# A change to a kernel

A Trainium2 kernel in raw Bass. Each change is traced through the code before it is run; then its result is given, and at the end why.

## The inputs

The reference program's inputs, by name, type and shape:

~~~text
x: float32 [6250, 96]
src: int32 [200000]
dst: int32 [200000]
edge_attr_96: float32 [200000, 96]
L0_gnn_W: float32 [96, 96]
L0_gnn_att_src: float32 [96]
L0_gnn_att_dst: float32 [96]
L0_gnn_bias: float32 [96]
L1_gnn_W_pre: float32 [96, 96]
L1_gnn_b_pre: float32 [96]
L1_gnn_W1: float32 [96, 96]
L1_gnn_b1: float32 [96]
L1_gnn_W2: float32 [96, 96]
L1_gnn_b2: float32 [96]
~~~

## The kernel

This version passes the check below.

~~~python
from contextlib import ExitStack
import concourse.bass as bass
from concourse import mybir
FP32 = mybir.dt.float32
INT32 = mybir.dt.int32
ALU = mybir.AluOpType
ACT = mybir.ActivationFunctionType
AX = mybir.AxisListType
P = 128
TILES = 8
SLOTS = 5
RING = 3
WIN = 72
FAR = 2.0 ** 50
NEG = -1e30
SLOPE = 0.2
EPS = 1e-5
CB = 4
def gnn(nc, x, src, dst, edge_attr, w0, att_src, att_dst, bias0, w_pre, b_pre, w1, b1, w2, b2, out):
    N, D = x.shape
    E = src.shape[0]
    GE = P * TILES
    GROUPS = -(-E // GE)
    ROUNDS = (GROUPS - 1) // SLOTS
    LAST = GROUPS - 1
    LAST_P = (E - LAST * GE) // TILES
    assert LAST == ROUNDS * SLOTS and LAST_P * TILES == E - LAST * GE
    D1 = D + 1
    D2 = D + 2
    CN = CB * P
    CHUNKS = -(-N // CN)
    LAST_N = N - (CHUNKS - 1) * CN
    assert LAST_N <= P and CHUNKS % RING == 1
    FULL = N // P
    NP = CHUNKS * CN
    assert NP >= N + WIN
    TG = GROUPS // 2
    assert GROUPS == 2 * TG and TG <= P
    MAXW = -(-(N - 1) // WIN)
    BITS = N.bit_length()
    ctx = ExitStack()
    with ctx:
        def sb(name, shape, dt=FP32):
            return ctx.enter_context(nc.sbuf_tensor(name, shape, dt))
        def sem(name):
            return ctx.enter_context(nc.semaphore(name))
        def sems(name, n):
            return [sem(f"{name}{i}") for i in range(n)]
        table0 = nc.dram_tensor("table0", (N, D2), FP32, kind="Internal").ap()
        table1 = nc.dram_tensor("table1", (N, D), FP32, kind="Internal").ap()
        iota = sb("iota", [P, NP], mybir.dt.int16)
        adst = sb("adst", [P, NP])
        peak = sb("peak", [P, NP])
        acc = sb("acc", [D1, NP])
        x1 = sb("x1", [P, NP // P, D])
        src_i = sb("src_i", [P, SLOTS, TILES], INT32)
        dst_i = sb("dst_i", [P, SLOTS, TILES], INT32)
        rows = sb("rows", [P, SLOTS, TILES * D2])
        attr = sb("attr", [P, SLOTS, TILES * D])
        onehot = sb("onehot", [P, SLOTS, TILES * WIN])
        other = sb("other", [P, TILES * WIN])
        score = sb("score", [P, TILES * WIN])
        top = sb("top", [P, WIN])
        top_col = sb("top_col", [WIN, 1])
        top_diag = sb("top_diag", [WIN, WIN])
        cand = sb("cand", [P, WIN])
        newp = sb("newp", [P, WIN])
        drop = sb("drop", [D1, WIN])
        fade = sb("fade", [D1, SLOTS, WIN])
        fade_x = sb("fade_x", [D1, WIN])
        onehot_x = sb("onehot_x", [P, TILES * WIN])
        no_node = sb("no_node", [P, TILES], INT32)
        far_dst = sb("far_dst", [P, SLOTS, TILES])
        ident = sb("ident", [P, P])
        ones = sb("ones", [P, P])
        zeros = sb("zeros", [P, P])
        w0x = sb("w0x", [D1, D2])
        w0t = sb("w0t", [D, D])
        att = sb("att", [D, 2])
        w0att = sb("w0att", [D, 2])
        w0dst = sb("w0dst", [D, P])
        w0both = sb("w0both", [D, P])
        turn_b = sb("turn_b", [D1, D1])
        w_prex = sb("w_prex", [D1, D])
        w1s = sb("w1s", [D, D])
        w2s = sb("w2s", [D, D])
        b1s = sb("b1s", [D, 1])
        b2s = sb("b2s", [D, 1])
        xs = sb("xs", [P, RING, CB * D])
        colw = sb("colw", [D1, RING, CN])
        colv = sb("colv", [D1, RING, CN])
        zcol = sb("zcol", [P, RING, CN])
        rowt = sb("rowt", [P, RING, CB * D2])
        rowu = sb("rowu", [P, RING, CB * D])
        den = sb("den", [P, RING, CB])
        rden = sb("rden", [P, RING, CB])
        bst = sb("bst", [P, CB, 6])
        mv = sb("mv", [P, RING, 2 * CB])
        var = sb("var", [P, RING, CB])
        rstd = sb("rstd", [P, RING, CB])
        newton = sb("newton", [P, CB])
        dsts = attr[0:TG, :, :].rearrange("p s n -> p (s n)")[:, 0:2 * GE].bitcast(INT32)\
            .rearrange("p (k e) -> p k e", k=2)
        low = sb("low", [TG, 2])
        high = sb("high", [TG, 2])
        steps_i = sb("steps_i", [TG, MAXW], INT32)
        more = sb("more", [TG, 2, MAXW])
        extra = sb("extra", [TG, 2])
        line = sb("line", [1, 2, GROUPS])
        upto = sb("upto", [1, GROUPS])
        run = sb("run", [1, GROUPS])
        win_tab = sb("win_tab", [1, 3, GROUPS], INT32)
        flat = onehot[0:1, :, :].rearrange("p s n -> p (s n)")
        flat_n = (CHUNKS - 1) * GROUPS
        begun = flat[:, 0:flat_n].rearrange("p (c g) -> p c g", g=GROUPS)
        ready = flat[:, flat_n:flat_n + (ROUNDS + 1) * (CHUNKS - 1)].rearrange("p (r c) -> p r c", c=CHUNKS - 1)
        since = sb("since", [1, CHUNKS - 1])
        ready_n = sb("ready_n", [1, ROUNDS + 1])
        due_tab = sb("due_tab", [1, 2, ROUNDS + 1], INT32)
        bank = [ctx.enter_context(nc.psum_tensor(f"bank{i}", [P, 512], FP32)) for i in range(8)]
        s_xa = sem("s_xa")
        s_xb = sem("s_xb")
        s_w0 = sem("s_w0")
        s_w = sem("s_w")
        s_turn = sem("s_turn")
        s_bias = sem("s_bias")
        s_dsts = sem("s_dsts")
        s_const = sem("s_const")
        s_fill = sem("s_fill")
        s_prep = sem("s_prep")
        s_prepc = sem("s_prepc")
        s_line = sem("s_line")
        s_tab0 = sem("s_tab0")
        s_tab = sem("s_tab")
        s_mark = sem("s_mark")
        s_v = sem("s_v")
        a_x = sem("a_x")
        a_t = sem("a_t")
        a_tc = sem("a_tc")
        a_row = sem("a_row")
        a_rowc = sem("a_rowc")
        a_keep = sem("a_keep")
        a_st = sems("a_st", RING)
        a_free = sem("a_free")
        a_h = sem("a_h")
        a_hc = sem("a_hc")
        a_col = sem("a_col")
        a_colc = sem("a_colc")
        a_peak = sem("a_peak")
        m_col = sem("m_col")
        m_t = sem("m_t")
        m_rden = sem("m_rden")
        m_th = sem("m_th")
        m_var = sem("m_var")
        m_dev = sem("m_dev")
        m_x1 = sem("m_x1")
        m_x1t = sem("m_x1t")
        m_colw = sem("m_colw")
        m_kc = sem("m_kc")
        m_kept = sem("m_kept")
        m_h = sem("m_h")
        m_g = sem("m_g")
        m_st = sem("m_st")
        m_v = sem("m_v")
        f_go = sem("f_go")
        f_y1 = sem("f_y1")
        f_g1 = sem("f_g1")
        f_y2 = sem("f_y2")
        f_g2 = sem("f_g2")
        f_s = sem("f_s")
        f_t = sem("f_t")
        f_var = sem("f_var")
        f_dev = sem("f_dev")
        f_o = sem("f_o")
        f_st = sem("f_st")
        f_v = sem("f_v")
        class Edge:
            def __init__(self, n):
                self.src = sems(f"e{n}_src", SLOTS)
                self.dst = sems(f"e{n}_dst", SLOTS)
                self.attr = sems(f"e{n}_attr", SLOTS)
                self.rows = sems(f"e{n}_rows", SLOTS)
                self.go = sem(f"e{n}_go")
                self.free = sem(f"e{n}_free")
                self.pad = sem(f"e{n}_pad")
                self.acc = sem(f"e{n}_acc")
                self.v = sem(f"e{n}_v")
        class Top:
            def __init__(self, n):
                self.top = sem(f"{n}_top")
                self.topt = sem(f"{n}_topt")
                self.away = sem(f"{n}_away")
                self.diag = sem(f"{n}_diag")
                self.topb = sem(f"{n}_topb")
                self.score = sem(f"{n}_score")
                self.w = sem(f"{n}_w")
        e0, e1 = Edge(0), Edge(1)
        t0, tx = Top("t0"), Top("tx")
        x0_acc, x1_acc = sem("x0_acc"), sem("x1_acc")
        x0_v, x1_v = sem("x0_v"), sem("x1_v")
        e0_far = sem("e0_far")
        e1_hot, e1_msg, x1_hot = sem("e1_hot"), sem("e1_msg"), sem("x1_hot")
        p_top, px_top = bank[0][0:WIN, 0:P], bank[3][0:WIN, 0:P]
        p_topb, px_topb = bank[1][:, 0:WIN], bank[4][:, 0:WIN]
        p_acc0, px_acc0 = bank[2][0:D1, 0:WIN], bank[5][0:D1, 0:WIN]
        p_node, p_node2 = bank[6], bank[7]
        p_acc1, px_acc1 = [bank[i][0:D, 0:WIN] for i in range(SLOTS)], bank[5][0:D, 0:WIN]
        assert SLOTS <= 5
        def by_tile(t):
            return t.rearrange("p (j n) -> p j n", j=TILES)
        def rows0(u):
            return rows[:, u, :].rearrange("p (j d) -> p j d", j=TILES)
        def rows1(u):
            return rows[:, u, 0:TILES * D].rearrange("p (j d) -> p j d", j=TILES)
        def over_tiles(t):
            return t[:, None, :].broadcast_to([P, TILES, WIN])
        def over_window(t):
            return t[:, :, None].broadcast_to([P, TILES, WIN])
        def by_block(t, w=D):
            return t[:, 0:CB * w].rearrange("p (b d) -> p b d", d=w)
        def columns(c):
            return bass.ds(c * CN, CN)
        def groups(eng, body, after_round=None):
            with eng.Fori(0, ROUNDS) as it:
                for u in range(SLOTS):
                    body(it * SLOTS + u, it, u)
                if after_round:
                    after_round(it)
            return body(LAST, ROUNDS, 0)
        chunk_regs = {}
        def due(eng, k, body):
            n = eng.value_load(due_tab[0:1, 0, bass.ds(k, 1)], min_val=0, max_val=CHUNKS - 1)
            with eng.If(n > 0):
                first = eng.value_load(due_tab[0:1, 1, bass.ds(k, 1)], min_val=0, max_val=CHUNKS - 2)
                if eng not in chunk_regs:
                    chunk_regs[eng] = eng.alloc_register("chunk")
                chunk_reg = chunk_regs[eng]
                eng.reg_mov(chunk_reg, first)
                with eng.Fori(0, n):
                    body(eng.snap(chunk_reg, min_val=0, max_val=CHUNKS - 2))
                    eng.reg_add(chunk_reg, chunk_reg, 1)
        def rest(eng, body):
            due(eng, ROUNDS, body)
            body(CHUNKS - 1, 1)
        def nodes(c, blocks):
            return bass.ds(c * CN, blocks * P)
        def chunks(eng, *stages, enter=None):
            most = max(lead for lead, _ in stages)
            rounds = (CHUNKS - most) // RING
            def peeled(t):
                for lead, body in stages:
                    if 0 <= t + lead < CHUNKS:
                        body(t + lead, (t + lead) % RING)
            for t in range(-most, 0):
                peeled(t)
            if enter:
                enter()
            with eng.Fori(0, rounds) as it:
                for u in range(RING):
                    for lead, body in stages:
                        body(it * RING + (u + lead), (u + lead) % RING)
            for t in range(rounds * RING, CHUNKS):
                peeled(t)
        class Steps:
            def __init__(self, eng, s, base, most):
                self.eng, self.s, self.base, self.n, self.most = eng, s, base, 0, most
            def step(self, ins):
                self.n += 1
                assert self.n <= self.most
                ins.then_inc(self.s, 1)
            def wait(self, n=None):
                self.eng.wait_ge(self.s, self.base + (n or self.n))
            def link(self, ins):
                self.step(ins)
                self.wait()
            def done(self):
                assert self.n == self.most
        block = ctx.enter_context(nc.Block())
        @block.sync
        def _(sp):
            part = 2 * CB
            sp.dma_start(w0x[0:D, 0:D], w0).then_inc(s_w0, 16)
            sp.dma_start(att[:, 0:1], att_src.rearrange("(d a) -> d a", a=1)).then_inc(s_w0, 16)
            sp.dma_start(att[:, 1:2], att_dst.rearrange("(d a) -> d a", a=1)).then_inc(s_w0, 16)
            sp.dma_start(x1[:, 0:part, :], x[0:part * P, :].rearrange("(b p) d -> p b d", p=P)).then_inc(s_xa, 16)
            sp.wait_ge(s_fill, 1)
            sp.dma_start(x1[:, part:FULL, :], x[part * P:FULL * P, :].rearrange("(b p) d -> p b d", p=P))\
                .then_inc(s_xb, 16)
            sp.dma_start(x1[0:N - FULL * P, FULL, :], x[FULL * P:N, :]).then_inc(s_xb, 16)
            sp.dma_start(w_prex[0:D, :], w_pre).then_inc(s_w, 16)
            sp.dma_start(w_prex[D:D1, :], b_pre.rearrange("(a d) -> a d", a=1)).then_inc(s_w, 16)
            sp.dma_start(w1s[:, :], w1).then_inc(s_w, 16)
            sp.dma_start(w2s[:, :], w2).then_inc(s_w, 16)
            sp.dma_start(b1s[:, :], b1.rearrange("(d a) -> d a", a=1)).then_inc(s_w, 16)
            sp.dma_start(b2s[:, :], b2.rearrange("(d a) -> d a", a=1)).then_inc(s_w, 16)
            sp.wait_ge(s_turn, 1)
            sp.dma_start(turn_b[D:D1, 0:D], bias0.rearrange("(a d) -> a d", a=1)).then_inc(s_bias, 16)
            def store_table():
                sp.sem_inc(a_free, RING)
                with sp.Fori(0, CHUNKS // RING) as it:
                    for u in range(RING):
                        c = it * RING + u
                        sp.wait_ge(a_rowc, c + 1)
                        sp.dma_start(table0[bass.ds(c * CN, CN), :].rearrange("(b p) d -> p b d", p=P),
                                     by_block(rowt[:, u, :], D2)).then_inc(a_st[u], 16)
                        sp.wait_ge(a_st[u], 16 * (it + 1))
                        sp.sem_inc(a_free, 1)
                sp.wait_ge(a_rowc, CHUNKS)
                sp.dma_start(table0[(CHUNKS - 1) * CN:N, :], rowt[0:LAST_N, 0, 0:D2]).then_inc(a_st[0], 16)
                sp.wait_ge(a_st[0], 16 * (CHUNKS // RING + 1))
            def load_edges(e, attrs):
                def body(g, it, u):
                    n = LAST_P * TILES if g is LAST else GE
                    m = n // TILES
                    sp.wait_ge(e.free, g + 1)
                    sp.dma_start(src_i[0:m, u, :], src[bass.ds(g * GE, n)].rearrange("(p j) -> p j", j=TILES))\
                        .then_inc(e.src[u], 16)
                    if g is LAST:
                        sp.dma_start(dst_i[:, u, :], no_node[:, :]).then_inc(e.pad, 16)
                        sp.wait_ge(e.pad, 16)
                    sp.dma_start(dst_i[0:m, u, :], dst[bass.ds(g * GE, n)].rearrange("(p j) -> p j", j=TILES))\
                        .then_inc(e.dst[u], 16)
                    if attrs:
                        sp.dma_start(attr[0:m, u, :],
                                     edge_attr[bass.ds(g * GE, n), :].rearrange("(p j) d -> p (j d)", j=TILES))\
                            .then_inc(e.attr[u], 16)
                return body
            store_table()
            groups(sp, load_edges(e0, False))
            sp.wait_ge(e0.free, GROUPS + SLOTS)
            groups(sp, load_edges(e1, True))
        @block.gpsimd
        def _(pool):
            pool.memset(ident[:, :], 0.0).then_inc(s_const, 1)
            pool.wait_ge(s_const, 1)
            pool.affine_select(out=ident[:, :], in_=ident[:, :], compare_op=ALU.not_equal, fill=1.0,
                               base=0, pattern=[[-1, P]], channel_multiplier=1).then_inc(s_const, 1)
            pool.iota(steps_i[:, :], pattern=[[WIN, MAXW]], base=WIN, channel_multiplier=0).then_inc(s_const, 1)
            pool.iota(iota[:, :], pattern=[[1, NP]], base=0, channel_multiplier=0).then_inc(s_const, 1)
            def gather(e, table, width):
                def body(g, it, u):
                    pool.wait_ge(e.src[u], 16 * (it + 1))
                    pool.sem_inc(e.go, 1)
                    for j in range(TILES):
                        pool.indirect_dma_start(rows[:, u, j * width:(j + 1) * width], None, table,
                                                bass.IndirectOffsetOnAxis(ap=src_i[:, u, j:j + 1], axis=0))\
                            .then_inc(e.rows[u], 16)
                return body
            pool.wait_ge(a_st[0], 16 * (CHUNKS // RING + 1))
            for u in range(1, RING):
                pool.wait_ge(a_st[u], 16 * (CHUNKS // RING))
            groups(pool, gather(e0, table0, D2))
            pool.wait_ge(m_st, 16 * CHUNKS)
            groups(pool, gather(e1, table1, D))
        @block.scalar
        def _(act):
            act.dma_start(dsts[:, 0, :], dst[0:TG * GE].rearrange("(p e) -> p e", e=GE)).then_inc(s_dsts, 16)
            act.dma_start(dsts[0:TG - 1, 1, :], dst[TG * GE:LAST * GE].rearrange("(p e) -> p e", e=GE))\
                .then_inc(s_dsts, 16)
            tail = E - LAST * GE
            rep = 64
            assert (GE - tail) % rep == 0 and tail >= rep
            act.dma_start(dsts[TG - 1:TG, 1, 0:tail], dst[LAST * GE:E].rearrange("(p e) -> p e", p=1))\
                .then_inc(s_dsts, 16)
            act.dma_start(dsts[TG - 1:TG, 1, tail:GE].rearrange("p (a b) -> p a b", b=rep),
                          dst[E - rep:E].rearrange("(p a b) -> p a b", p=1, a=1)
                          .broadcast_to([1, (GE - tail) // rep, rep])).then_inc(s_dsts, 16)
            def turned(c, u):
                act.wait_ge(a_t, c + 1)
                act.activation(colw[0:D, u, :], bank[u][0:D, :], ACT.Copy).then_inc(a_tc, 1)
            def back_copied(c, u):
                act.wait_ge(a_h, c + 1)
                act.activation(acc[:, columns(c)], bank[3 + u][0:D1, :], ACT.Copy).then_inc(a_hc, 1)
            def columns0(c, u):
                act.wait_ge(a_col, c + 1)
                act.activation(adst[:, columns(c)], bank[u][:, :], ACT.Copy)
                act.activation(zcol[:, u, :], bank[3 + u][:, :], ACT.Copy, scale=SLOPE).then_inc(a_colc, 1)
            act.wait_ge(s_fill, 2)
            chunks(act, (2, turned), (0, back_copied))
            chunks(act, (0, columns0))
            def away(g, it, u):
                first = act.value_load(win_tab[0:1, 0, bass.ds(g, 1)], min_val=0, max_val=(MAXW + 1) << BITS)
                act.reg_alu(act_lo, first, (1 << BITS) - 1, ALU.bitwise_and)
                lo = act.snap(act_lo, min_val=0, max_val=N - 1)
                act.wait_ge(e0.dst[u], 16 * (it + 1))
                act.activation(far_dst[:, u, :], dst_i[:, u, :], ACT.Copy, scale=-FAR).then_inc(e0_far, 1)
                act.wait_ge(e0_far, g + 1)
                for j in range(TILES):
                    last = act.activation(by_tile(onehot[:, u, :])[:, j, :], iota[:, bass.ds(lo, WIN)], ACT.Square,
                                          scale=FAR, bias=far_dst[:, u, j:j + 1])
                last.then_inc(t0.away, 1)
            act_lo = act.alloc_register("window")
            def weights(g, it, u):
                if g is not LAST:
                    away(g + 1, it + (u + 1) // SLOTS, (u + 1) % SLOTS)
                act.wait_ge(t0.score, g + 1)
                act.activation(fade[:, u, :], drop[:, :], ACT.Exp)
                act.activation(onehot[:, u, :], score[:, :], ACT.Exp).then_inc(t0.w, 1)
                further = act.value_load(win_tab[0:1, 1, bass.ds(g, 1)], min_val=0, max_val=MAXW)
                with act.If(further > 0):
                    before = act.value_load(win_tab[0:1, 2, bass.ds(g, 1)], min_val=0, max_val=GROUPS * MAXW)
                    with act.Fori(0, further) as k:
                        act.wait_ge(tx.score, before + k + 1)
                        act.activation(fade_x[:, :], drop[:, :], ACT.Exp)
                        act.activation(onehot_x[:, :], score[:, :], ACT.Exp).then_inc(tx.w, 1)
            act.wait_ge(s_tab, 2)
            def middle(c, blocks=CB):
                act.wait_ge(m_rden, c + 1)
                for b in range(blocks):
                    last = act.activation(rowu[:, 0, b * D:(b + 1) * D], p_node[:, b * D1:b * D1 + D], ACT.Tanh,
                                          scale=rden[:, 0, b:b + 1])
                last.then_inc(m_th, 1)
                act.wait_ge(m_var, c + 1)
                act.activation(var[:, 1, 0:blocks], var[:, 0, 0:blocks], ACT.Sqrt).then_inc(m_dev, 1)
                act.wait_ge(m_x1t, c + 1)
                act.activation(colw[0:D, 0, 0:blocks * P], p_node2[0:D, 0:blocks * P], ACT.Copy).then_inc(m_colw, 1)
                act.wait_ge(m_h, c + 1)
                act.activation(rowt[:, 0, 0:blocks * D], p_node2[:, 0:blocks * D], ACT.Gelu).then_inc(m_g, 1)
                act.wait_ge(m_g, c + 1)
                store(table1, c, blocks).then_inc(m_st, 16)
                act.activation(x1[:, bass.ds(c * CB, blocks), :], by_block(xs[:, 0, :])[:, 0:blocks, :], ACT.Copy)\
                    .then_inc(m_kept, 1)
                act.wait_ge(m_st, 16 * (c + 1))
            def store(dram, c, blocks):
                if blocks == CB:
                    return act.dma_start(dram[bass.ds(c * CN, CN), :].rearrange("(b p) d -> p b d", p=P),
                                         by_block(rowt[:, 0, :]))
                return act.dma_start(dram[c * CN:N, :], rowt[0:LAST_N, 0, 0:D])
            act.sem_inc(t0.w, 1)
            away(0, 0, 0)
            groups(act, weights, lambda it: due(act, it, middle))
            rest(act, middle)
            def final(c, blocks=CB):
                act.wait_ge(f_y1, c + 1)
                act.activation(colw[0:D, 0, 0:blocks * P], p_node[0:D, 0:blocks * P], ACT.Gelu, bias=b1s[:, 0:1])\
                    .then_inc(f_g1, 1)
                act.wait_ge(f_y2, c + 1)
                act.activation(colv[0:D, 0, 0:blocks * P], p_node2[0:D, 0:blocks * P], ACT.Gelu, bias=b2s[:, 0:1])\
                    .then_inc(f_g2, 1)
                act.wait_ge(f_var, c + 1)
                act.activation(var[:, 1, 0:blocks], var[:, 0, 0:blocks], ACT.Sqrt).then_inc(f_dev, 1)
                act.wait_ge(f_o, c + 1)
                store(out, c, blocks).then_inc(f_st, 16)
                act.wait_ge(f_st, 16 * (c + 1))
            with act.Fori(0, ROUNDS) as it:
                due(act, it, final)
            rest(act, final)
        @block.tensor
        def _(pe):
            pe.wait_ge(s_w0, 16 * 3)
            pe.wait_ge(s_const, 4)
            pe.wait_ge(s_fill, 2)
            pe.transpose(bank[7][0:D, 0:D], w0x[0:D, 0:D], ident[0:D, 0:D]).then_inc(s_prep, 1)
            pe.wait_ge(s_prepc, 1)
            pe.matmul(bank[7][0:D, 128:130], w0t[:, :], att[:, :], start=True, stop=True).then_inc(s_prep, 1)
            pe.wait_ge(s_prepc, 2)
            def turn(c, u):
                pe.wait_ge(a_x, c + 1)
                for b in range(CB):
                    last = pe.transpose(bank[u][0:D, b * P:(b + 1) * P], xs[:, u, b * D:(b + 1) * D], ident[:, :])
                last.then_inc(a_t, 1)
            def project(c, u):
                pe.wait_ge(a_tc, c + 1)
                for b in range(CB):
                    last = pe.matmul(bank[3 + u][:, b * D2:(b + 1) * D2], colw[:, u, b * P:(b + 1) * P], w0x[:, :],
                                     start=True, stop=True)
                last.then_inc(a_row, 1)
            def turn_back(c, u):
                pe.wait_ge(a_rowc, c + 1)
                for b in range(CB):
                    last = pe.transpose(bank[3 + u][0:D1, b * P:(b + 1) * P],
                                        rowt[:, u, b * D2:b * D2 + D1], ident[:, :])
                last.then_inc(a_h, 1)
            chunks(pe, (2, turn), (1, project), (0, turn_back))
            pe.wait_ge(s_tab0, 1)
            for k in range(2):
                pe.matmul(bank[7][0:1, k * TG:(k + 1) * TG], low[:, k:k + 1], ident[0:TG, 0:TG], start=True, stop=True)
                last = pe.matmul(bank[7][0:1, GROUPS + k * TG:GROUPS + (k + 1) * TG], extra[:, k:k + 1],
                                 ident[0:TG, 0:TG], start=True, stop=True)
            last.then_inc(s_line, 1)
            def by_column(c, u):
                xt = peak[0:D, columns(c)]
                pe.wait_ge(a_peak, c + 1)
                pe.matmul(bank[u][:, :], w0dst[:, :], xt, start=True, stop=True)
                pe.matmul(bank[3 + u][:, :], w0both[:, :], xt, start=True, stop=True).then_inc(a_col, 1)
            pe.wait_ge(a_hc, CHUNKS)
            pe.wait_ge(a_keep, CHUNKS)
            chunks(pe, (0, by_column))
            pe.wait_ge(a_peak, CHUNKS + RING)
            pe.matmul(p_acc0, zeros[:, 0:D1], zeros[:, 0:WIN], start=True, stop=True).then_inc(e0.acc, 1)
            pe.wait_ge(s_tab, 2)
            def spread_top(t, top_t, topb, n):
                pe.wait_ge(t.top, n)
                pe.transpose(top_t, top[:, :], ident[:, :]).then_inc(t.topt, 1)
                pe.wait_ge(t.diag, n)
                pe.matmul(topb, ones[0:WIN, :], top_diag[:, :], start=True, stop=True).then_inc(t.topb, 1)
            def window_sum(total, weights, u, tiles):
                for j in tiles:
                    last = pe.matmul(total, rows0(u)[:, j, 0:D1], by_tile(weights)[:, j, :],
                                     start=j == 0, stop=j == TILES - 1)
                return last
            def attend(g, it, u):
                further = pe.value_load(win_tab[0:1, 1, bass.ds(g, 1)], min_val=0, max_val=MAXW)
                with pe.If(further > 0):
                    before = pe.value_load(win_tab[0:1, 2, bass.ds(g, 1)], min_val=0, max_val=GROUPS * MAXW)
                    with pe.Fori(0, further) as k:
                        spread_top(tx, px_top, px_topb, before + k + 1)
                        pe.wait_ge(tx.w, before + k + 1)
                        window_sum(px_acc0, onehot_x[:, :], u, range(TILES)).then_inc(x0_acc, 1)
                if g is not LAST and u == SLOTS - 1:
                    due(pe, it, middle)
                pe.wait_ge(t0.w, g + 2)
                pe.wait_ge(e0.free, g + SLOTS)
                window_sum(p_acc0, onehot[:, u, :], u, range(TILES // 2))
                if g is not LAST:
                    spread_top(t0, p_top, p_topb, g + 2)
                window_sum(p_acc0, onehot[:, u, :], u, range(TILES // 2, TILES)).then_inc(e0.acc, 1)
            def middle(c, blocks=CB):
                pe.wait_ge(m_col, c + 1)
                for b in range(blocks):
                    last = pe.matmul(p_node[:, b * D1:(b + 1) * D1], colv[:, 0, b * P:(b + 1) * P], turn_b[:, :],
                                     start=True, stop=True)
                last.then_inc(m_t, 1)
                pe.wait_ge(m_x1, c + 1)
                for b in range(blocks):
                    last = pe.transpose(p_node2[0:D, b * P:(b + 1) * P], xs[:, 0, b * D:(b + 1) * D], ident[:, :])
                last.then_inc(m_x1t, 1)
                pe.wait_ge(m_colw, c + 1)
                for b in range(blocks):
                    last = pe.matmul(p_node2[:, b * D:(b + 1) * D], colw[:, 0, b * P:(b + 1) * P], w_prex[:, :],
                                     start=True, stop=True)
                last.then_inc(m_h, 1)
            pe.wait_ge(s_w, 16 * 6)
            pe.wait_ge(s_bias, 16)
            spread_top(t0, p_top, p_topb, 1)
            groups(pe, attend)
            rest(pe, middle)
            pe.matmul(p_acc1[SLOTS - 1], zeros[:, 0:D], zeros[:, 0:WIN], start=True, stop=True).then_inc(e1.acc, 1)
            def window1(total, hot, u, counted):
                for j in range(TILES):
                    last = pe.matmul(total, rows1(u)[:, j, :], by_tile(hot)[:, j, :],
                                     start=j == 0, stop=j == TILES - 1)
                last.then_inc(counted, 1)
            def gather_sum(g, it, u):
                pe.wait_ge(e1_hot, g + 1)
                pe.wait_ge(e1_msg, g + 1)
                window1(p_acc1[u], onehot[:, u, :], u, e1.acc)
                further = pe.value_load(win_tab[0:1, 1, bass.ds(g, 1)], min_val=0, max_val=MAXW)
                with pe.If(further > 0):
                    before = pe.value_load(win_tab[0:1, 2, bass.ds(g, 1)], min_val=0, max_val=GROUPS * MAXW)
                    with pe.Fori(0, further) as k:
                        pe.wait_ge(x1_hot, before + k + 1)
                        window1(px_acc1, onehot_x[:, :], u, x1_acc)
            def final(c, blocks=CB):
                pe.wait_ge(f_go, c + 1)
                pe.matmul(p_node[0:D, 0:blocks * P], w1s[:, :], acc[0:D, nodes(c, blocks)], start=True, stop=True)\
                    .then_inc(f_y1, 1)
                pe.wait_ge(f_g1, c + 1)
                pe.matmul(p_node2[0:D, 0:blocks * P], w2s[:, :], colw[0:D, 0, 0:blocks * P], start=True, stop=True)\
                    .then_inc(f_y2, 1)
                pe.wait_ge(f_s, c + 1)
                for b in range(blocks):
                    last = pe.transpose(p_node[:, b * D:(b + 1) * D], colv[0:D, 0, b * P:(b + 1) * P],
                                        ident[0:D, 0:D])
                last.then_inc(f_t, 1)
            groups(pe, gather_sum, lambda it: due(pe, it, final))
            rest(pe, final)
        @block.vector
        def _(v):
            v.sem_inc(e0.free, SLOTS - 1)
            v.sem_inc(e1.free, SLOTS - 1)
            v.memset(x1[:, N // P:NP // P, :], 0.0).then_inc(s_fill, 1)
            v.memset(ones[:, :], 1.0)
            v.memset(run[:, :], 1.0)
            v.memset(zeros[:, :], 0.0)
            v.memset(no_node[:, :], -1)
            v.memset(fade[:, :, :], 1.0)
            v.memset(colw[D:D1, :, :], 1.0)
            v.memset(w0x[D:D1, :], 0.0).then_inc(s_v, 1)
            v.wait_ge(s_v, 1)
            v.memset(w0x[D:D1, D:D1], 1.0)
            v.memset(w0x[0:D, D:D1], 0.0).then_inc(s_fill, 1)
            v.wait_ge(s_const, 2)
            v.tensor_copy(turn_b[:, :], ident[0:D1, 0:D1]).then_inc(s_turn, 1)
            v.wait_ge(s_prep, 1)
            v.tensor_copy(w0t[:, :], bank[7][0:D, 0:D]).then_inc(s_prepc, 1)
            v.wait_ge(s_prep, 2)
            v.tensor_copy(w0x[0:D, D1:D2], bank[7][0:D, 128:129])
            v.tensor_copy(w0att[:, :], bank[7][0:D, 128:130]).then_inc(s_v, 1)
            v.wait_ge(s_v, 2)
            v.tensor_scalar(w0dst[:, :], ones[0:D, :], w0att[:, 1:2], None, ALU.mult)
            v.tensor_scalar(w0both[:, :], ones[0:D, :], w0att[:, 0:1], w0att[:, 1:2], ALU.mult, ALU.add)\
                .then_inc(s_prepc, 1)
            v.wait_ge(s_xa, 16)
            def stage(c, u):
                v.tensor_copy(by_block(xs[:, u, :]), x1[:, bass.ds(c * CB, CB), :]).then_inc(a_x, 1)
            def keep_turned(c, u):
                v.wait_ge(a_tc, c + 1)
                v.tensor_copy(peak[0:D, columns(c)], colw[0:D, u, :]).then_inc(a_keep, 1)
            def copy_out(c, u):
                v.wait_ge(a_row, c + 1)
                v.wait_ge(a_free, c + 1)
                v.tensor_copy(rowt[:, u, :], bank[3 + u][:, 0:CB * D2]).then_inc(a_rowc, 1)
            chunks(v, (2, stage), (1, keep_turned), (0, copy_out), enter=lambda: v.wait_ge(s_xb, 32))
            v.sem_inc(a_peak, RING)
            v.wait_ge(s_dsts, 64)
            v.wait_ge(s_const, 4)
            v.tensor_reduce(low[:, :], dsts[:, :, :], AX.X, ALU.min)
            v.tensor_reduce(high[:, :], dsts[:, :, :], AX.X, ALU.max).then_inc(s_v, 1)
            v.wait_ge(s_v, 3)
            v.tensor_tensor(high[:, :], high[:, :], low[:, :], ALU.subtract).then_inc(s_v, 1)
            v.wait_ge(s_v, 4)
            v.tensor_tensor(more[:, :, :], high[:, :, None].broadcast_to([TG, 2, MAXW]),
                            steps_i[:, None, :].broadcast_to([TG, 2, MAXW]), ALU.is_ge).then_inc(s_v, 1)
            v.wait_ge(s_v, 5)
            v.tensor_reduce(extra[:, :], more[:, :, :], AX.X, ALU.add).then_inc(s_tab0, 1)
            v.wait_ge(s_line, 1)
            v.tensor_copy(line[:, :, :].rearrange("p a g -> p (a g)"), bank[7][0:1, 0:2 * GROUPS]).then_inc(s_v, 1)
            v.wait_ge(s_v, 6)
            v.tensor_copy(win_tab[:, 1, :], line[:, 1, :])
            v.scalar_tensor_tensor(win_tab[:, 0, :], line[:, 1, :], float(1 << BITS), line[:, 0, :], ALU.mult, ALU.add)
            v.tensor_tensor_scan(upto[:, :], run[:, :], line[:, 1, :], 0.0, ALU.mult, ALU.add).then_inc(s_v, 1)
            v.wait_ge(s_v, 7)
            v.tensor_tensor(win_tab[:, 2, :], upto[:, :], line[:, 1, :], ALU.subtract).then_inc(s_tab, 1)
            v.tensor_tensor(begun, line[:, 0, None, :].broadcast_to([1, CHUNKS - 1, GROUPS]),
                            iota[0:1, CN:CHUNKS * CN:CN][:, :, None].broadcast_to([1, CHUNKS - 1, GROUPS]),
                            ALU.is_lt).then_inc(s_v, 1)
            v.wait_ge(s_v, 8)
            v.tensor_tensor(begun, begun, iota[0:1, 1:GROUPS + 1][:, None, :].broadcast_to([1, CHUNKS - 1, GROUPS]),
                            ALU.mult).then_inc(s_v, 1)
            v.wait_ge(s_v, 9)
            v.tensor_reduce(since[:, :], begun, AX.X, ALU.max).then_inc(s_v, 1)
            v.wait_ge(s_v, 10)
            v.tensor_tensor(ready[:, :, :], since[:, None, :].broadcast_to([1, ROUNDS + 1, CHUNKS - 1]),
                            iota[0:1, SLOTS - 1:GROUPS + SLOTS - 1:SLOTS][:, :, None]
                            .broadcast_to([1, ROUNDS + 1, CHUNKS - 1]), ALU.is_le).then_inc(s_v, 1)
            v.wait_ge(s_v, 11)
            v.tensor_reduce(ready_n[:, :], ready[:, :, :], AX.X, ALU.add).then_inc(s_v, 1)
            v.memset(due_tab[:, 1, 0:1], 0)
            v.wait_ge(s_v, 12)
            v.tensor_copy(due_tab[:, 0, 0:1], ready_n[:, 0:1])
            v.tensor_tensor(due_tab[:, 0, 1:ROUNDS + 1], ready_n[:, 1:ROUNDS + 1], ready_n[:, 0:ROUNDS],
                            ALU.subtract)
            v.tensor_copy(due_tab[:, 1, 1:ROUNDS + 1], ready_n[:, 0:ROUNDS]).then_inc(s_tab, 1)
            v.wait_ge(s_tab, 2)
            def peaks(c, u):
                v.wait_ge(a_colc, c + 1)
                v.tensor_tensor(peak[:, columns(c)], bank[3 + u][:, :], zcol[:, u, :], ALU.max).then_inc(a_peak, 1)
            chunks(v, (0, peaks))
            v.wait_ge(a_peak, CHUNKS + RING)
            prev_reg = v.alloc_register("prev_window")
            now_reg = v.alloc_register("window")
            at_reg = v.alloc_register("at_window")
            def load_window(g):
                return v.value_load(win_tab[0:1, 0, bass.ds(g, 1)], min_val=0, max_val=(MAXW + 1) << BITS)
            windows = {}
            def set_window(before, now, u):
                if u == 0:
                    v.reg_mov(prev_reg, before)
                    v.reg_mov(now_reg, now)
                else:
                    windows["before"], windows["now"] = before, now
            def window(u, name):
                if u == 0:
                    windows["before"] = v.snap(prev_reg, min_val=0, max_val=N - 1)
                    windows["now"] = v.snap(now_reg, min_val=0, max_val=(MAXW + 1) << BITS)
                now = windows["now"]
                lo_reg, further_reg = v.alloc_register(f"lo_{name}"), v.alloc_register(f"further_{name}")
                v.reg_alu(lo_reg, now, (1 << BITS) - 1, ALU.bitwise_and)
                v.reg_alu(further_reg, now, BITS, ALU.logical_shift_right)
                lo = v.snap(lo_reg, True, min_val=0, max_val=N - 1)
                further = v.snap(further_reg, True, min_val=0, max_val=MAXW)
                return lo, further, windows["before"]
            def scores(st, lo, u):
                st.link(v.tensor_tensor(by_tile(other[:, :]), over_window(dst_i[:, u, :]),
                                        over_tiles(iota[:, bass.ds(lo, WIN)]), ALU.not_equal))
                st.link(v.scalar_tensor_tensor(by_tile(other[:, :]), by_tile(other[:, :]), NEG,
                                               over_window(rows0(u)[:, :, D1]), ALU.mult, ALU.add))
            def largest(t):
                v.tensor_reduce(top[:, :], other[:, :].rearrange("p (j n) -> p n j", j=TILES), AX.X, ALU.max)\
                    .then_inc(t.top, 1)
            def shift(st, lo):
                st.step(v.tensor_tensor(by_tile(score[:, :]), by_tile(other[:, :]),
                                        over_tiles(adst[:, bass.ds(lo, WIN)]), ALU.add))
            def new_peak(st, t, n, lo, p_top_, p_topb_, ahead=None):
                here = bass.ds(lo, WIN)
                v.wait_ge(t.topt, n)
                st.link(v.tensor_reduce(top_col[:, :], p_top_, AX.X, ALU.max))
                v.tensor_scalar(top_diag[:, :], ident[0:WIN, 0:WIN], top_col[:, 0:1], None, ALU.mult)\
                    .then_inc(t.diag, 1)
                v.scalar_tensor_tensor(score[:, :], score[:, :], SLOPE, score[:, :], ALU.mult, ALU.max)
                v.wait_ge(t.topb, n)
                st.link(v.tensor_tensor(cand[:, :], p_topb_, adst[:, here], ALU.add))
                st.link(v.scalar_tensor_tensor(cand[:, :], cand[:, :], SLOPE, cand[:, :], ALU.mult, ALU.max))
                st.link(v.tensor_tensor(newp[:, :], cand[:, :], peak[:, here], ALU.max))
                st.step(v.tensor_tensor(drop[:, :], peak[0:D1, here], newp[0:D1, :], ALU.subtract))
                v.tensor_tensor(by_tile(score[:, :]), by_tile(score[:, :]), over_tiles(newp[:, :]), ALU.subtract)\
                    .then_inc(t.score, 1)
                got = ahead() if ahead else None
                st.wait()
                st.step(v.tensor_tensor(peak[:, here], cand[:, :], peak[:, here], ALU.max))
                return got
            STEPS0 = 9
            STEPSX = 11
            def attend(g, it, u):
                lo, further, prev = window(u, f"0_{u}_{g is LAST}")
                st = Steps(v, e0.v, g * STEPS0, STEPS0)
                v.wait_ge(t0.away, g + 1)
                v.wait_ge(e0.rows[u], 16 * TILES * (it + 1))
                st.link(v.scalar_tensor_tensor(by_tile(other[:, :]), by_tile(onehot[:, u, :]), -1.0,
                                               over_window(rows0(u)[:, :, D1]), ALU.mult, ALU.add))
                largest(t0)
                v.wait_ge(t0.w, g + 1)
                shift(st, lo)
                after = new_peak(st, t0, g + 1, lo, p_top, p_topb, None if g is LAST else lambda: load_window(g + 1))
                before_here = bass.ds(prev, WIN)
                st.link(v.tensor_tensor(acc[:, before_here], acc[:, before_here], fade[:, (u - 1) % SLOTS, :], ALU.mult))
                v.wait_ge(e0.acc, g + 1)
                v.tensor_tensor(acc[:, before_here], acc[:, before_here], p_acc0, ALU.add).then_inc(e0.free, 1)
                st.done()
                with v.If(further > 0):
                    before = v.value_load(win_tab[0:1, 2, bass.ds(g, 1)], min_val=0, max_val=GROUPS * MAXW)
                    v.reg_mov(at_reg, lo)
                    with v.Fori(0, further) as k:
                        v.wait_ge(t0.w, g + 2)
                        v.reg_add(at_reg, at_reg, WIN)
                        at = v.snap(at_reg, min_val=0, max_val=N - 1)
                        n = v.snap(before + k, min_val=0, max_val=GROUPS * MAXW)
                        sx = Steps(v, x0_v, n * STEPSX, STEPSX)
                        scores(sx, at, u)
                        largest(tx)
                        shift(sx, at)
                        new_peak(sx, tx, n + 1, at, px_top, px_topb)
                        v.wait_ge(x0_acc, n + 1)
                        sx.link(v.tensor_tensor(acc[:, bass.ds(at, WIN)], acc[:, bass.ds(at, WIN)], fade_x[:, :], ALU.mult))
                        sx.link(v.tensor_tensor(acc[:, bass.ds(at, WIN)], acc[:, bass.ds(at, WIN)], px_acc0, ALU.add))
                        sx.done()
                if g is not LAST:
                    set_window(lo, after, (u + 1) % SLOTS)
                return lo
            def normed(st, y, blocks, made, rooted, n, to, given):
                for b in range(blocks):
                    last = v.bn_stats(bst[:, b, :], y[:, b, :])
                st.link(last)
                v.sem_inc(s_mark, 1)
                for b in range(blocks):
                    last = v.bn_aggr(mv[:, 0, 2 * b:2 * b + 2], bst[:, b, :])
                st.link(last)
                here = slice(0, blocks)
                v.tensor_scalar(var[:, 0, here], mv[:, 0, :].rearrange("p (b k) -> p b k", k=2)[:, here, 1], EPS, None,
                                ALU.add).then_inc(made, 1)
                v.wait_ge(rooted, n)
                st.link(v.reciprocal(rstd[:, 0, here], var[:, 1, here]))
                st.link(v.scalar_tensor_tensor(newton[:, here], var[:, 0, here], -0.5, rstd[:, 0, here],
                                               ALU.mult, ALU.mult))
                st.link(v.tensor_tensor(newton[:, here], newton[:, here], rstd[:, 0, here], ALU.mult))
                st.link(v.scalar_tensor_tensor(rstd[:, 0, here], newton[:, here], 1.5, rstd[:, 0, here],
                                               ALU.add, ALU.mult))
                for b in range(blocks):
                    last = v.tensor_scalar(to[:, b, :], y[:, b, :], mv[:, 0, 2 * b:2 * b + 1], rstd[:, 0, b:b + 1],
                                           ALU.subtract, ALU.mult)
                last.then_inc(given, 1)
            def middle(c, blocks=CB):
                st = Steps(v, m_v, c * 8, 8)
                v.tensor_copy(colv[:, 0, 0:blocks * P], acc[:, nodes(c, blocks)]).then_inc(m_col, 1)
                v.wait_ge(m_t, c + 1)
                st.link(v.tensor_scalar(den[:, 0, 0:blocks], by_block(p_node[:, :], D1)[:, 0:blocks, D], 1e-16, None,
                                        ALU.add))
                v.reciprocal(rden[:, 0, 0:blocks], den[:, 0, 0:blocks]).then_inc(m_rden, 1)
                v.wait_ge(m_th, c + 1)
                y = by_block(rowu[:, 0, :])[:, 0:blocks, :]
                st.link(v.tensor_tensor(y, y, x1[:, bass.ds(c * CB, blocks), :], ALU.add))
                normed(st, y, blocks, m_var, m_dev, c + 1, by_block(xs[:, 0, :]), m_x1)
                v.wait_ge(m_colw, c + 1)
                v.sem_inc(s_mark, 1)
                v.tensor_copy(acc[0:D, nodes(c, blocks)], colw[0:D, 0, 0:blocks * P]).then_inc(m_kc, 1)
                v.wait_ge(m_kc, c + 1)
                st.done()
            def middle_due(it):
                v.wait_ge(e0.free, it * SLOTS + 2 * SLOTS - 1)
                due(v, it, middle)
            set_window(0, load_window(0), 0)
            prev = groups(v, attend, middle_due)
            v.wait_ge(e0.acc, GROUPS + 1)
            v.tensor_tensor(acc[:, bass.ds(prev, WIN)], acc[:, bass.ds(prev, WIN)], fade[:, 0, :], ALU.mult).then_inc(s_v, 1)
            v.wait_ge(s_v, 13)
            v.tensor_tensor(acc[:, bass.ds(prev, WIN)], acc[:, bass.ds(prev, WIN)], p_acc0, ALU.add).then_inc(e0.free, 1)
            v.wait_ge(e0.free, GROUPS + SLOTS)
            rest(v, middle)
            v.wait_ge(m_kc, CHUNKS)
            def message(g, it, u):
                lo, further, prev = window(u, f"1_{u}_{g is LAST}")
                v.wait_ge(e1.dst[u], 16 * (it + 1))
                v.tensor_tensor(by_tile(onehot[:, u, :]), over_window(dst_i[:, u, :]),
                                over_tiles(iota[:, bass.ds(lo, WIN)]), ALU.is_equal).then_inc(e1_hot, 1)
                v.wait_ge(e1.rows[u], 16 * TILES * (it + 1))
                v.wait_ge(e1.attr[u], 16 * (it + 1))
                v.tensor_tensor(rows[:, u, 0:TILES * D], rows[:, u, 0:TILES * D], attr[:, u, :], ALU.mult)\
                    .then_inc(e1_msg, 1)
                v.wait_ge(e1.free, g + SLOTS - 1)
                v.wait_ge(e1.acc, g + 1)
                here = bass.ds(prev, WIN)
                v.tensor_tensor(acc[0:D, here], acc[0:D, here], p_acc1[(u - 1) % SLOTS], ALU.add).then_inc(e1.free, 1)
                after = None if g is LAST else load_window(g + 1)
                with v.If(further > 0):
                    before = v.value_load(win_tab[0:1, 2, bass.ds(g, 1)], min_val=0, max_val=GROUPS * MAXW)
                    v.reg_mov(at_reg, lo)
                    with v.Fori(0, further) as k:
                        v.reg_add(at_reg, at_reg, WIN)
                        at = v.snap(at_reg, min_val=0, max_val=N - 1)
                        v.tensor_tensor(by_tile(onehot_x[:, :]), over_window(dst_i[:, u, :]),
                                        over_tiles(iota[:, bass.ds(at, WIN)]), ALU.is_equal).then_inc(x1_hot, 1)
                        v.wait_ge(x1_acc, before + k + 1)
                        v.wait_ge(e1.free, g + SLOTS)
                        v.tensor_tensor(acc[0:D, bass.ds(at, WIN)], acc[0:D, bass.ds(at, WIN)], px_acc1, ALU.add)\
                            .then_inc(x1_v, 1)
                        v.wait_ge(x1_v, before + k + 1)
                if g is not LAST:
                    set_window(lo, after, (u + 1) % SLOTS)
                return lo
            def final(c, blocks=CB):
                st = Steps(v, f_v, c * 7, 7)
                v.sem_inc(f_go, 1)
                v.wait_ge(f_g2, c + 1)
                v.tensor_tensor(colv[0:D, 0, 0:blocks * P], colv[0:D, 0, 0:blocks * P], acc[0:D, nodes(c, blocks)],
                                ALU.add).then_inc(f_s, 1)
                v.wait_ge(f_t, c + 1)
                y = by_block(rowu[:, 0, :])[:, 0:blocks, :]
                st.link(v.tensor_tensor(y, by_block(p_node[:, :])[:, 0:blocks, :], x1[:, bass.ds(c * CB, blocks), :],
                                        ALU.add))
                normed(st, y, blocks, f_var, f_dev, c + 1, by_block(rowt[:, 0, :]), f_o)
                v.wait_ge(f_o, c + 1)
                st.done()
            def final_due(it):
                v.wait_ge(e1.free, it * SLOTS + 2 * SLOTS - 1)
                due(v, it, final)
            set_window(0, load_window(0), 0)
            prev = groups(v, message, final_due)
            v.wait_ge(e1.acc, GROUPS + 1)
            v.wait_ge(e1.free, GROUPS + SLOTS - 1)
            v.tensor_tensor(acc[0:D, bass.ds(prev, WIN)], acc[0:D, bass.ds(prev, WIN)], p_acc1[0], ALU.add)\
                .then_inc(e1.free, 1)
            v.wait_ge(e1.free, GROUPS + SLOTS)
            rest(v, final)
_INS = ['x', 'src', 'dst', 'edge_attr_96', 'L0_gnn_W', 'L0_gnn_att_src', 'L0_gnn_att_dst', 'L0_gnn_bias',
        'L1_gnn_W_pre', 'L1_gnn_b_pre', 'L1_gnn_W1', 'L1_gnn_b1', 'L1_gnn_W2', 'L1_gnn_b2']
def kernel(**inputs):
    import numpy as _np
    import concourse.bacc as _bacc
    from concourse import mybir as _mybir
    from concourse.bass_utils import run_bass_kernel_spmd as _run
    nc = _bacc.Bacc("TRN2", target_bir_lowering=False, num_devices=1)
    arrays, args = {}, []
    for name in _INS:
        a = _np.ascontiguousarray(inputs[name])
        arrays[f"in_{name}_dram"] = a
        args.append(nc.dram_tensor(f"in_{name}_dram", a.shape, _mybir.dt.from_np(a.dtype), kind="ExternalInput").ap())
    shape = inputs['x'].shape
    args.append(nc.dram_tensor("out_0_dram", shape, _mybir.dt.float32, kind="ExternalOutput").ap())
    gnn(nc, *args)
    r = _run(nc, [arrays], core_ids=[0])
    return r.results[0]["out_0_dram"]
~~~

## The check

Each version is built for the chip and then run in the instruction-level simulator with its race detector on. The run must end, and the outputs must be finite and agree with the reference within bounds. A version can fail by a data race, a semaphore race, a deadlock, NaN or inf, wrong values, a read of memory that it has not written, or a refusal by the build. The simulator fills memory that was never written with NaN and refuses most reads of bytes that still belong to an earlier tile.

## Change 1, to the kernel above

~~~diff
--- before.py
+++ after.py
@@ -142,10 +142,10 @@
         a_keep = sem("a_keep")
         a_st = sems("a_st", RING)
         a_free = sem("a_free")
+        a_col = sem("a_col")
+        a_colc = sem("a_colc")
         a_h = sem("a_h")
         a_hc = sem("a_hc")
-        a_col = sem("a_col")
-        a_colc = sem("a_colc")
         a_peak = sem("a_peak")
         m_col = sem("m_col")
         m_t = sem("m_t")
@@ -368,15 +368,15 @@
             def turned(c, u):
                 act.wait_ge(a_t, c + 1)
                 act.activation(colw[0:D, u, :], bank[u][0:D, :], ACT.Copy).then_inc(a_tc, 1)
-            def back_copied(c, u):
+            def columns0(c, u):
                 act.wait_ge(a_h, c + 1)
-                act.activation(acc[:, columns(c)], bank[3 + u][0:D1, :], ACT.Copy).then_inc(a_hc, 1)
-            def columns0(c, u):
+                act.activation(acc[0:D, columns(c)], bank[6][0:D, :], ACT.Copy).then_inc(a_hc, 1)
                 act.wait_ge(a_col, c + 1)
                 act.activation(adst[:, columns(c)], bank[u][:, :], ACT.Copy)
                 act.activation(zcol[:, u, :], bank[3 + u][:, :], ACT.Copy, scale=SLOPE).then_inc(a_colc, 1)
             act.wait_ge(s_fill, 2)
-            chunks(act, (2, turned), (0, back_copied))
+            act.sem_inc(a_hc, 1)
+            chunks(act, (0, turned))
             chunks(act, (0, columns0))
             def away(g, it, u):
                 first = act.value_load(win_tab[0:1, 0, bass.ds(g, 1)], min_val=0, max_val=(MAXW + 1) << BITS)
@@ -465,13 +465,7 @@
                     last = pe.matmul(bank[3 + u][:, b * D2:(b + 1) * D2], colw[:, u, b * P:(b + 1) * P], w0x[:, :],
                                      start=True, stop=True)
                 last.then_inc(a_row, 1)
-            def turn_back(c, u):
-                pe.wait_ge(a_rowc, c + 1)
-                for b in range(CB):
-                    last = pe.transpose(bank[3 + u][0:D1, b * P:(b + 1) * P],
-                                        rowt[:, u, b * D2:b * D2 + D1], ident[:, :])
-                last.then_inc(a_h, 1)
-            chunks(pe, (2, turn), (1, project), (0, turn_back))
+            chunks(pe, (1, turn), (0, project))
             pe.wait_ge(s_tab0, 1)
             for k in range(2):
                 pe.matmul(bank[7][0:1, k * TG:(k + 1) * TG], low[:, k:k + 1], ident[0:TG, 0:TG], start=True, stop=True)
@@ -481,9 +475,11 @@
             def by_column(c, u):
                 xt = peak[0:D, columns(c)]
                 pe.wait_ge(a_peak, c + 1)
+                pe.wait_ge(a_hc, c + 1)
+                pe.matmul(bank[6][0:D, :], w0x[0:D, 0:D], xt, start=True, stop=True).then_inc(a_h, 1)
                 pe.matmul(bank[u][:, :], w0dst[:, :], xt, start=True, stop=True)
                 pe.matmul(bank[3 + u][:, :], w0both[:, :], xt, start=True, stop=True).then_inc(a_col, 1)
-            pe.wait_ge(a_hc, CHUNKS)
+            pe.wait_ge(a_rowc, CHUNKS)
             pe.wait_ge(a_keep, CHUNKS)
             chunks(pe, (0, by_column))
             pe.wait_ge(a_peak, CHUNKS + RING)
@@ -576,6 +572,7 @@
             v.memset(no_node[:, :], -1)
             v.memset(fade[:, :, :], 1.0)
             v.memset(colw[D:D1, :, :], 1.0)
+            v.memset(acc[D:D1, :], 1.0)
             v.memset(w0x[D:D1, :], 0.0).then_inc(s_v, 1)
             v.wait_ge(s_v, 1)
             v.memset(w0x[D:D1, D:D1], 1.0)
~~~

### Trace

1. Hunks in order.
 - Semaphores: `a_col`, `a_colc` are declared before `a_h`, `a_hc`; names and number stay.
 - ACT: `back_copied` goes. `columns0` now waits `a_h`, copies `bank[6][0:D, :]` to `acc[0:D, columns(c)]` and increments `a_hc`. `act.sem_inc(a_hc, 1)` is added, and `chunks(act, (0, turned))` drops the lead of 2.
 - PE: `turn_back` goes; the stages become `(1, turn), (0, project)`.
 - PE `by_column`: waits `a_hc`, adds a matmul into bank 6 with `w0x[0:D, 0:D]`, increments `a_h`. The wait before the loop becomes `a_rowc >= CHUNKS`.
 - DVE: `v.memset(acc[D:D1, :], 1.0)`.

2. The semaphore declarations only change allocation order, and each name is still bound before its use.

3. Is the value the same? Before, acc received the transpose of columns 0..D of `rowt`, that is h and the constant 1 column. Now `matmul(bank[6][0:D, :], w0x[0:D, 0:D], xt)` gives w0ᵀ·xᵀ, which is hᵀ, with K = D and M = D. `xt = peak[0:D, columns(c)]` is xᵀ from `keep_turned`. Row D was 1 in every column, padding included, since `colw` row D is 1 and `w0x[D:D1, D:D1]` is 1; the memset gives 1 over all NP columns. Padding columns of xᵀ are 0, as `x1[:, N // P:NP // P, :]` is zeroed. The values agree.

4. Legality: the output is 512 fp32 columns, one 2 KiB bank, and both operands are fp32 in SBUF at partition 0. The input name `edge_attr_96` points to D = 96; the memset then starts at partition 96, as the existing memset of `colw[D:D1, :, :]` does. `start=True, stop=True` overwrites, so old bits in bank 6 do not matter.

5. Who writes the new matmul's operands? `w0x[0:D, 0:D]` comes from the DMA on `s_w0`, and PE waits 48 at its start. `xt` is complete by `pe.wait_ge(a_keep, CHUNKS)`, which stays. The later writer of the same peak columns is `peaks(c)`, which waits `a_colc >= c + 1`. That follows `a_col >= c + 1`, carried by the last of the three matmuls. The Trainium skill's TensorE page states that MATMULs start and end in program order, so the bank 6 matmul has finished reading by then.

6. Bank 6 has one buffer for all chunks. The count on `a_hc`: the `sem_inc` gives 1. by_column(0) waits 1 and passes; ACT copies and makes it 2. by_column(1) waits 2, so copy 0 is done. by_column(5) waits 6 = 1 + copies 0..4. The last, c = CHUNKS-1, waits CHUNKS = 1 + (CHUNKS-1) copies. Can another increment meet one of these waits? Only ACT increments `a_hc`, and copy c needs `a_h >= c + 1`, whose matmul already needed `a_hc >= c + 1`. Each value has one source. `a_h` likewise rises only from this matmul.

7. Is bank 6 in use by anyone else then? `p_node` uses begin in `middle`, long after `a_peak >= CHUNKS + RING` on PE. The early matmuls and `s_line` use bank 7. Banks 0..2 and 3..5 serve the ring.

8. The removed `turn_back` took with it a per-chunk `a_rowc` wait on PE. Does `project(c)` now overwrite `bank[3 + u]` before `copy_out(c-3)` has read it? project(3) writes bank 3 and waits `a_tc >= 4`, from turned(3), after `a_t >= 4`, from turn(3), after `a_x >= 4`, from stage(3). DVE runs at t = 0: stage(2), keep(1), copy_out(0); at t = 1: stage(3). So copy_out(0) precedes stage(3) on the strict FIFO DVE queue, and the pipeline flush between operations means the earlier PSUM read is over. The same chain serves a middle trip, project(7) behind copy_out(4), and the last chunk in slot 0. `a_x` is thus the closing count.

9. Ring `bank[u]`: turn(c) runs at PE trip c-1, after project(c-2) waited `a_tc >= c - 1`, so turned(c-3) has read the bank. Ring `colw`: turned(3) overwrites slot 0 read by project(0) and keep_turned(0). turn(3) comes at trip 2, after project(1), so project(0) is complete; keep(0) sits before stage(3) on DVE. Ring `xs`: stage(3) follows keep(2), which waited `a_tc >= 3`, behind turn(2) and therefore turn(0).

10. Can the shorter lead deadlock? PE: turn(0); turn(1), project(0); turn(2), project(1). DVE: stage(0); stage(1), keep(0); stage(2), keep(1), copy_out(0). keep(1) needs turn(1), which PE issues after turn(0) and before project(0), needing only stage(1). copy_out(0) needs project(0), which needs turned(0). turn(2) needs stage(2), issued before copy_out(0). ACT needs only `a_t`. No cycle arises. `chunks` with most = 1 runs (CHUNKS-1)/RING full rounds, so the last project is peeled in slot 0; for ACT with most = 0 the last `turned` is peeled the same way.

11. Reuse by `by_column`: `bank[3 + u]` was read by `copy_out`, closed by `pe.wait_ge(a_rowc, CHUNKS)`. `bank[u]` was read by `turned`, closed by the `a_tc` waits in `project`. Within the loop, by_column(3) waits `a_peak >= 4` = RING + peaks(0), which follows columns0(0). DVE reaches `peaks` after `s_line`, which PE sends before this loop, so nothing circles.

12. Readers of acc: DVE `attend` starts after `a_peak >= CHUNKS + RING`. Each `peaks(c)` waited `a_colc >= c + 1`, which ACT posts two activations after its acc copy, in a strict FIFO. `adst` relies on that queue too. The row D memset precedes the `s_fill` increment to 2 that ACT waits for, and DVE's many later semaphore waits cover its own reads. `rowt` loses a reader only; `a_free` still guards the store.

13. Weighing: no step found a fault. The riskiest new access is `project(c)` writing `bank[3 + u]` without the per-chunk `a_rowc` wait; `stage(c)` following `copy_out(c-3)` on DVE, through `a_x`, `a_t` and `a_tc`, closes it. The single bank 6 is closed by `pe.wait_ge(a_hc, c + 1)`. The forecast is that the version passes.

Verdict before the run: it passes the check (chance of passing: 90 in 100).

### Result

The version passed the check.

## Why change 1 passed

A near version failed with a data race:

~~~text
RaceCondition: Single-core race (core 0)
WRITE(peak) without proper synchronization with prior op READ(peak) which is PE instruction #113, but this WRITE is only synchronized with PE instructions through #112.
Prior Instruction I-1585 :  PE Matmult wait:S[a_hc]>=R[PE_tmp_1573] out=[dt.float32@bank6_set:[[512, 96], [1, 512]]] in=[dt.float32@peak_set:R[PE_tmp_1580][[6656, 96], [1, 512]], dt.float32@w0x_set:[[98, 96], [1, 96]]] start_tensor_calc=True stop_tensor_calc=True tile_size=(128, 128) tile_position=(0, 0)  update:S[a_h]++1
[cut]
~~~

From that version to this one:

~~~diff
--- before.py
+++ after.py
@@ -370,9 +370,9 @@
                 act.activation(colw[0:D, u, :], bank[u][0:D, :], ACT.Copy).then_inc(a_tc, 1)
             def columns0(c, u):
+                act.wait_ge(a_h, c + 1)
+                act.activation(acc[0:D, columns(c)], bank[6][0:D, :], ACT.Copy).then_inc(a_hc, 1)
                 act.wait_ge(a_col, c + 1)
                 act.activation(adst[:, columns(c)], bank[u][:, :], ACT.Copy)
                 act.activation(zcol[:, u, :], bank[3 + u][:, :], ACT.Copy, scale=SLOPE).then_inc(a_colc, 1)
-                act.wait_ge(a_h, c + 1)
-                act.activation(acc[0:D, columns(c)], bank[6][0:D, :], ACT.Copy).then_inc(a_hc, 1)
             act.wait_ge(s_fill, 2)
             act.sem_inc(a_hc, 1)
@@ -476,8 +476,8 @@
                 xt = peak[0:D, columns(c)]
                 pe.wait_ge(a_peak, c + 1)
+                pe.wait_ge(a_hc, c + 1)
+                pe.matmul(bank[6][0:D, :], w0x[0:D, 0:D], xt, start=True, stop=True).then_inc(a_h, 1)
                 pe.matmul(bank[u][:, :], w0dst[:, :], xt, start=True, stop=True)
                 pe.matmul(bank[3 + u][:, :], w0both[:, :], xt, start=True, stop=True).then_inc(a_col, 1)
-                pe.wait_ge(a_hc, c + 1)
-                pe.matmul(bank[6][0:D, :], w0x[0:D, 0:D], xt, start=True, stop=True).then_inc(a_h, 1)
             pe.wait_ge(a_rowc, CHUNKS)
             pe.wait_ge(a_keep, CHUNKS)
~~~

The place most easily broken is `peak`. The new matmul reads `xt = peak[0:D, columns(c)]`, and `peaks(c)` later overwrites those columns. `peaks(c)` waits only `a_colc >= c + 1`; ACT raises that after its wait on `a_col`, which the `bank[3 + u]` matmul increments. Here the bank 6 matmul is issued before that matmul, and the Trainium skill's TensorE page says MATMULs start and complete in program order, so `a_col` covers all three reads.

The near version issued the bank 6 matmul after the `a_col` increment. Its message fits: the prior READ is PE instruction #113, writing bank 6 and updating `a_h`, while the WRITE to `peak` is ordered only through #112, likely the matmul that increments `a_col`. The message does not name the writer; `peaks` is the likely one.

The ACT lines moved as well: `act.wait_ge(a_h, c + 1)` and the copy into `acc` now stand before the `a_colc` increment. So `a_colc` also follows the `a_h` wait and, on ACT's FIFO queue, the copy of the same chunk. Moving only one of the two places is not run.

Deciding rule: a semaphore that a matmul increments covers the matmuls that precede that increment in order. The message shows it for the near version, and the TensorE page gives the order used here.

The trace in hindsight. Step 5 decided it: `a_col` is "carried by the last of the three matmuls", the very order the near version lacked.

Step 9 is false in "stage(3) follows keep(2), which waited `a_tc >= 3`, behind turn(2)". DVE runs `stage(3)` first at t = 1, so it follows keep(1), which waited `a_tc >= 2`, behind turn(1). turn(0) is still earlier, so the ring holds.

Step 8 leans on "the pipeline flush", though the Vector page says an instruction that is not held starts earlier; the FIFO queue and in-order completion are what the checker accepted. The pass settles that for the simulator, not the chip. Steps 6, 10 and 11 recount correctly.

To carry over. When a matmul is added that reads a buffer a later stage overwrites, check that it is issued before the matmul whose increment releases that overwrite, or that the overwriter waits, directly or through another engine's wait, on the added matmul's own semaphore.
